# A change to a kernel

A Trainium2 kernel in Tile for eight cores. Each change is traced through the code before it is run; then its result is given, and at the end why.

## The inputs

From the reference program:

~~~python
kernel_name = 'mk_adj_resnorm_d2_adj_64_36567a'
def setup_float32(seed: int = 0):
    np.random.seed(seed)
    _w = jnp.asarray
    def _rec_inputs():
        import jax
        import jax.numpy as jnp
        _gk = jax.random.key(0)
        x = -0.0002928 + 1 * jax.random.normal(jax.random.fold_in(_gk, 1), (8, 2048, 64), jnp.float32)
        _w = (1.0 + jnp.arange(2048, dtype=jnp.float32)) ** -0.5
        _w = _w / _w.mean()
        _pij = jnp.clip(0.00390625 * _w[:, None] * _w[None, :], 0.0, 1.0)
        _a = jax.random.uniform(jax.random.fold_in(_gk, 2), (2048, 2048)) < _pij
        _a = jnp.logical_or(_a, jnp.swapaxes(_a, -1, -2))
        _a = jnp.logical_or(_a, jnp.eye(2048, dtype=bool))
        _af = _a.astype(jnp.float32)
        _af = _af / jnp.maximum(_af.sum(-1, keepdims=True), 1.0)
        adj = _af
        return x, adj
    x, adj = _rec_inputs()
    def _L0_gnn_setup():
        import jax, jax.numpy as jnp
        import numpy as np
        key = jax.random.key(0)
        ks = jax.random.split(key, 5)
        B, N, IN, OUT, K, D = (32, 2048, 64, 64, 3, 16)
        x = jax.random.normal(ks[0], (B, N, IN), dtype=jnp.float32)
        A = jax.random.uniform(ks[1], (N, N), dtype=jnp.float32)
        A = A / jnp.sum(A, axis=-1, keepdims=True)
        embedding = jax.random.normal(ks[2], (N, D), dtype=jnp.float32) * 0.3
        weight = jax.random.normal(ks[3], (D, K, IN, OUT), dtype=jnp.float32) * 0.1
        bias = jax.random.normal(ks[4], (D, OUT), dtype=jnp.float32) * 0.1
        return {'x': x, 'A': A, 'embedding': embedding, 'weight': weight, 'bias': bias}
    _L0_gnn_all = _L0_gnn_setup()
    _L0_gnn_in = {k: v for k, v in _L0_gnn_all.items() if k in ('embedding', 'weight', 'bias', )}
    del _L0_gnn_all
    def _L1_gnn_setup():
        import jax, jax.numpy as jnp
        import numpy as np
        CHEB_K = 3
        EMBED_DIM = 16
        DIM_IN = 64
        DIM_OUT = 64
        key = jax.random.key(0)
        k1, k2, k3, k4, k5 = jax.random.split(key, 5)
        B, N, C, D = (32, 2048, DIM_IN, EMBED_DIM)
        x = jax.random.normal(k1, (B, N, C), dtype=jnp.float32)
        node_embeddings = jax.random.normal(k2, (N, D), dtype=jnp.float32)
        lap = jax.random.normal(k3, (N, N), dtype=jnp.float32) / jnp.sqrt(jnp.float32(N))
        weights_pool = jax.random.normal(k4, (D, CHEB_K + 1, C, DIM_OUT), dtype=jnp.float32) * 0.05
        bias_pool = jax.random.normal(k5, (D, DIM_OUT), dtype=jnp.float32) * 0.05
        return {'x': x, 'node_embeddings': node_embeddings, 'lap': lap, 'weights_pool': weights_pool, 'bias_pool': bias_pool}
    _L1_gnn_all = _L1_gnn_setup()
    _L1_gnn_in = {k: v for k, v in _L1_gnn_all.items() if k in ('node_embeddings', 'weights_pool', 'bias_pool', )}
    del _L1_gnn_all
    return {
        "x": x,
        "adj": adj,
        "L0_gnn_embedding": _L0_gnn_in["embedding"],
        "L0_gnn_weight": _L0_gnn_in["weight"],
        "L0_gnn_bias": _L0_gnn_in["bias"],
        "L1_gnn_node_embeddings": _L1_gnn_in["node_embeddings"],
        "L1_gnn_weights_pool": _L1_gnn_in["weights_pool"],
        "L1_gnn_bias_pool": _L1_gnn_in["bias_pool"],
    }
def setup_inputs():
    return {k: jnp.asarray(v).astype(jnp.bfloat16) for k, v in setup_float32(0).items()}
~~~

## The kernel

This version passes the check below.

~~~python
from concourse import mybir
import concourse.bass as bass
from concourse.libnrt import PhysicalAddress, get_dma_mask_from_physical, logical_to_physical_core_id
from concourse.kernels.custom_comms.operand import DstId, remote_transfer
from concourse.masks import make_identity
BF = mybir.dt.bfloat16
F32 = mybir.dt.float32
ALU = mybir.AluOpType
AF = mybir.ActivationFunctionType
AX = mybir.AxisListType
GROUPS = [list(range(8))]
def input_shard_spec():
    return {}
class Kern:
    def __init__(self, tc, ins, outs, sb, ps):
        self.tc, self.nc, self.ins, self.out, self.sb, self.ps = tc, tc.nc, ins, outs[0], sb, ps
        self.flip = 0
    def evac(self, out, in_, scale=None, eng=None):
        nc = self.nc
        if eng is None:
            self.flip = (self.flip + 1) % 9
            eng = "s" if self.flip % 2 == 0 or self.flip == 1 else "v"
        if eng == "s":
            if scale is None:
                nc.scalar.copy(out, in_)
            else:
                nc.scalar.activation(out=out, in_=in_, func=AF.Copy, scale=scale)
        else:
            if scale is None:
                nc.vector.tensor_copy(out, in_)
            else:
                nc.vector.tensor_scalar(out=out, in0=in_, scalar1=scale, scalar2=None, op0=ALU.mult)
    def mm_bank(self):
        return self.ps.tile([128, 512], F32, name="mmb", tag="mm", bufs=4)
    def mm_bank_bf(self):
        return self.ps.tile([128, 1024], BF, name="mmt", tag="mm", bufs=4)
    def big_bank_bf(self):
        return self.ps.tile([128, 1024], BF, name="bigt", tag="big", bufs=4)
    def big_bank(self):
        return self.ps.tile([128, 512], F32, name="bigb", tag="big", bufs=4)
    def load(self):
        nc, sb, ins = self.nc, self.sb, self.ins
        t = lambda shape, name, dt=BF: sb.tile(shape, dt, name=name)
        self.e_all = t([128, 16, 16], "e_all")
        self.e_own = [t([128, 2, 16], "e_own0"), t([128, 2, 16], "e_own1")]
        self.bias = [t([128, 2, 64], "bias0"), t([128, 2, 64], "bias1")]
        self.a_sb = sb.tile([128, 2, 2048], BF, name="a_sb", tag="apt")
        self.x_all = sb.tile([128, 8192], BF, name="x_all", tag="xall")
        self.xo = sb.tile([128, 8, 2, 64], BF, name="xo")
        self.e_ownB = t([64, 2, 2, 16], "e_ownB")
        e0, e1 = ins["L0_gnn_embedding"], ins["L1_gnn_node_embeddings"]
        W0 = ins["L0_gnn_weight"].rearrange("d k i o -> d (k i) o")
        self.W1 = ins["L1_gnn_weights_pool"].rearrange("d k i o -> d (k i) o")
        xv = self.x_all[:].rearrange("p (b f) -> p b f", b=8)
        sync = nc.sync
        def x_part(b0, b1, eng):
            eng.dma_start(
                out=xv[:, b0:b1], in_=ins["x"][b0:b1].rearrange("b (j t) c -> j b (t c)", t=16)
            )
        def w0a(g):
            sync.dma_start(out=self.wr[32 * g : 32 * g + 16], in_=W0[:, 0:128, :])
        nc.scalar.dma_start(out=self.e_all[:], in_=e1.rearrange("(j t) d -> j t d", t=16))
        x_part(0, 2, nc.scalar)
        pid = nc.sync.partition_id()
        own = bass.ds(pid * 2, 2)
        A = ins["adj"].rearrange("(j t) m -> j t m", t=16)
        for q in range(2):
            sync.dma_start(out=self.a_sb[:, q : q + 1], in_=A[:, bass.ds(pid * 2 + q, 1), :])
        sync.dma_start(out=self.e_own[1][:], in_=e1.rearrange("(j t) d -> j t d", t=16)[:, own, :])
        sync.dma_start(out=self.e_own[0][:], in_=e0.rearrange("(j t) d -> j t d", t=16)[:, own, :])
        x_part(2, 4, sync)
        for g in range(2):
            w0a(g)
        x_part(4, 8, sync)
        for g in range(2, 4):
            w0a(g)
        for jp in range(2):
            sync.dma_start(
                out=self.e_ownB[:, jp], in_=e0.rearrange("(a j t) d -> a j t d", j=2, t=16)[:, jp, own, :]
            )
        sync.dma_start(
            out=self.xo[:], in_=ins["x"].rearrange("b (j t) c -> j b t c", t=16)[:, :, own, :]
        )
        for l, n in ((0, "L0_gnn_bias"), (1, "L1_gnn_bias_pool")):
            for g in range(4):
                sync.dma_start(
                    out=self.bias[l][32 * g : 32 * g + 16], in_=ins[n][:, :].unsqueeze(1).to_broadcast([16, 2, 64])
                )
        for g in range(4):
            for jp in range(2):
                r = 32 * g + 16 * jp
                sync.dma_start(out=self.wrB[r : r + 16, 64 * jp : 64 * jp + 64], in_=W0[:, 128:192, :])
    def load_W1A(self):
        for g in range(4):
            self.nc.sync.dma_start(out=self.wr[32 * g : 32 * g + 16], in_=self.W1[:, 0:128, :])
    def load_W1B(self):
        self.wrB1 = self.sb.tile([128, 128, 64], BF, name="wrB1", tag="wrB")
        for g in range(4):
            self.nc.sync.dma_start(out=self.wrB1[32 * g : 32 * g + 16], in_=self.W1[:, 128:256, :])
    def consts(self):
        nc, sb = self.nc, self.sb
        t = lambda shape, name, dt=BF: sb.tile(shape, dt, name=name)
        self.wr = t([128, 128, 64], "wr")
        wr = self.wr[:].rearrange("p k o -> p (k o)")
        nc.gpsimd.memset(wr[:, 4096:].bitcast(F32), 0.0)
        nc.vector.memset(wr[:, :4096].bitcast(F32), 0.0)
        nc.vector.memset(wr[:, 0 : 64 * 65 : 65], 1.0)
        self.erep = [t([128, 2, 4, 32], "erep0"), t([128, 2, 4, 32], "erep1")]
        for l in (1, 0):
            nc.vector.memset(self.erep[l][:], 0.0)
            nc.vector.memset(self.erep[l][:, :, :, 16:17], 1.0)
        self.ident = t([128, 128], "ident")
        make_identity(nc, self.ident[:])
        self.mhalf = t([128, 128], "mhalf")
        nc.gpsimd.tensor_scalar(out=self.mhalf[:], in0=self.ident[:], scalar1=-0.5, scalar2=None, op0=ALU.mult)
        self.wrB = sb.tile([128, 128, 64], BF, name="wrB", tag="wrB")
        nc.gpsimd.memset(self.wrB[:].rearrange("p k o -> p (k o)").bitcast(F32), 0.0)
        self.xq = [t([128, 4, 2, 128], "xq")]
        self.cmat = t([128, 128], "cmat")
        nc.gpsimd.memset(self.cmat[:], 0.0)
        for q in range(2):
            nc.gpsimd.memset(self.cmat[64 * q : 64 * q + 64, 64 * q : 64 * q + 64], -1.0 / 64)
        nc.gpsimd.tensor_tensor(out=self.cmat[:], in0=self.cmat[:], in1=self.ident[:], op=ALU.add)
        nc.scalar.preload_act_table_set("natural_log_exp_and_others")
        self.eps = t([128, 1], "eps", F32)
        nc.vector.memset(self.eps[:], 1e-5)
        self.P = t([128, 2, 2048], "P")
        self.mx = t([128, 2, 5], "mx", F32)
        self.st = t([128, 2, 4], "smst", F32)
        nc.gpsimd.memset(self.mx[:, :, 4:5], 0.0)
        self.XA = [sb.tile([128, 128, 2, 8], BF, name="XA0", tag="XA"), None]
        self.XB = [sb.tile([128, 64, 2, 2, 8], BF, name="XB0", tag="XB"), None]
        nc.gpsimd.memset(self.XB[0][0:64, :, 1], 0.0)
        nc.gpsimd.memset(self.XB[0][64:128, :, 0], 0.0)
        self.WA = [sb.tile([128, 128, 2, 64], BF, name="WA0", tag="WA"), None]
        self.WB = [t([128, 64, 2, 64], "WB0"), t([128, 128, 2, 64], "WB1")]
        self.AT = t([128, 16, 2, 128], "AT")
        self.eT = [t([128, 2, 128], "eT0"), t([128, 2, 128], "eT1")]
        self.eTB = t([128, 2, 64], "eTB")
        self.yT = [t([128, 8, 32], f"yT{k}") for k in range(4)]
        self.eT_all = t([128, 2048], "eT_all")
    def embed_own(self, l):
        nc = self.nc
        rep = self.erep[l]
        p = self.big_bank_bf()
        for q in range(2):
            nc.tensor.transpose(
                p[:, 128 * q : 128 * q + 128], rep[:, q].rearrange("p g d -> p (g d)"), self.ident[:]
            )
        self.evac(self.eT[l][:].rearrange("p q j -> p (q j)"), p[:, 0:256], eng="s")
    def rep_own(self, l):
        self.nc.vector.tensor_copy(
            self.erep[l][:, :, :, 0:16], self.e_own[l][:].unsqueeze(2).to_broadcast([128, 2, 4, 16])
        )
    def rep_B0(self):
        self.erepB = self.sb.tile([64, 2, 4, 2, 16], BF, name="erepB")
        for q in range(2):
            self.nc.vector.tensor_copy(
                self.erepB[:, q], self.e_ownB[:, :, q].unsqueeze(1).to_broadcast([64, 4, 2, 16])
            )
    def embed_B0(self):
        nc, rep = self.nc, self.erepB
        p = self.mm_bank_bf()
        for q in range(2):
            nc.tensor.transpose(
                p[:, 64 * q : 64 * q + 64], rep[:, q].rearrange("a g j d -> a (g j d)"), self.ident[0:64, 0:64]
            )
        self.evac(self.eTB[:].rearrange("p q a -> p (q a)"), p[:, 0:128], eng="s")
    def embed_all(self):
        nc, sb = self.nc, self.sb
        rep = sb.tile([128, 16, 8, 16], BF, name="erepall", tag="t1all")
        nc.vector.tensor_copy(rep[:], self.e_all[:].unsqueeze(2).to_broadcast([128, 16, 8, 16]))
        for half in range(2):
            p = self.mm_bank_bf()
            for i in range(8):
                nc.tensor.transpose(
                    p[:, 128 * i : 128 * i + 128],
                    rep[:, 8 * half + i].rearrange("p g d -> p (g d)"),
                    self.ident[:],
                )
            self.evac(self.eT_all[:, 1024 * half : 1024 * half + 1024], p[:], eng="v")
    def adj_T(self, q, h, eng):
        p = self.mm_bank_bf()
        pv = p[:].rearrange("p (t j) -> p t j", t=8)
        for t in range(8):
            self.nc.tensor.transpose(pv[:, t], self.a_sb[:, q, 8 * h + t :: 16], self.ident[:])
        self.evac(self.AT[:, 8 * h : 8 * h + 8, q], pv, eng=eng)
    def scores(self, q, gs, bank):
        banks = []
        for g in gs:
            b = bank()
            self.nc.tensor.matmul(
                b[:],
                lhsT=self.eT[1][32 * g : 32 * g + 16, q, :],
                rhs=self.eT_all[32 * g : 32 * g + 16, 512 * g : 512 * g + 512],
                start=True, stop=True, tile_position=(32 * g, 0),
            )
            banks.append(b)
        return banks
    def softmax_max(self, q, gs, banks):
        for g, b in zip(gs, banks):
            self.nc.vector.reduce_max(out=self.mx[:, q, g : g + 1], in_=b[:], axis=AX.X)
    def softmax_shift(self, q):
        nc, st = self.nc, self.st
        nc.vector.reduce_max(out=st[:, q, 0:1], in_=self.mx[:, q], axis=AX.X)
        nc.vector.tensor_scalar(
            out=st[:, q, 0:1], in0=st[:, q, 0:1], scalar1=-1.0, scalar2=None, op0=ALU.mult
        )
        nc.scalar.activation(out=st[:, q, 1:2], in_=st[:, q, 0:1], func=AF.Exp)
    def softmax_exp(self, q, gs, banks):
        for g, b in zip(gs, banks):
            self.nc.scalar.activation(
                out=self.P[:, q, 512 * g : 512 * g + 512], in_=b[:], func=AF.Exp, bias=self.st[:, q, 0:1],
            )
    def softmax_step(self, q, step, kind, i, groups=4):
        gs = (0, 1) if step % 2 == 0 else (2, 3)
        e = "ssss" if step < 2 else "vvvv"
        if step == 2:
            self.softmax_shift(q)
        banks = self.scores(q, gs, self.big_bank)
        copies = self.unit(kind, i + step // 2, groups, e, gs)
        if step < 2:
            self.softmax_max(q, gs, banks)
        else:
            self.softmax_exp(q, gs, banks)
        for c in copies:
            c()
    def softmax_norm(self, q, eng):
        nc, st = self.nc, self.st
        nc.vector.tensor_scalar(
            out=self.P[:, q], in0=self.P[:, q], scalar1=st[:, q, 1:2], scalar2=None,
            op0=ALU.max, op1=ALU.add, accum_out=st[:, q, 2:3],
        )
        nc.vector.reciprocal(st[:, q, 3:4], st[:, q, 2:3])
        eng.tensor_scalar(
            out=self.P[:, q], in0=self.P[:, q], scalar1=st[:, q, 3:4], scalar2=None, op0=ALU.mult
        )
    def apt_T(self, q, h, eng):
        p = self.mm_bank_bf()
        pv = p[:].rearrange("p (t j) -> p t j", t=8)
        for t in range(8):
            m = 128 * (8 * h + t)
            self.nc.tensor.transpose(pv[:, t], self.P[:, q, m : m + 128], self.ident[:])
        return lambda: self.evac(self.PT[:, 8 * h : 8 * h + 8, q], pv, eng=eng)
    def wgen(self, l, raw, W, g, o, eng, rows=16):
        nc = self.nc
        b = self.big_bank()
        for k in range(2):
            nc.tensor.matmul(
                b[:, 256 * k : 256 * k + 256],
                lhsT=raw[32 * g : 32 * g + rows, :, o + k],
                rhs=self.eT[l][32 * g : 32 * g + rows].rearrange("p q j -> p (q j)"),
                start=True, stop=True, tile_position=(32 * g, 0),
            )
        return lambda: self.evac(
            W[:, :, :, o : o + 2].rearrange("p j q o -> p o q j"),
            b[:].rearrange("p (o q j) -> p o q j", o=2, q=2), eng=eng,
        )
    def wgen_B0(self, g, o, eng):
        nc = self.nc
        b = self.big_bank()
        for k in range(4):
            nc.tensor.matmul(
                b[:, 128 * k : 128 * k + 128],
                lhsT=self.wrB[32 * g : 32 * g + 32, :, o + k],
                rhs=self.eTB[32 * g : 32 * g + 32].rearrange("p q a -> p (q a)"),
                start=True, stop=True, tile_position=(32 * g, 0),
            )
        return lambda: self.evac(
            self.WB[0][:, :, :, o : o + 4].rearrange("p a q o -> p o q a"),
            b[:].rearrange("p (o q a) -> p o q a", o=4, q=2), eng=eng,
        )
    def unit(self, kind, i, groups=4, e="svsv", gs=range(4)):
        if kind == "A0":
            es = [self.wgen(0, self.wr, self.WA[0], g % groups, 8 * i + 2 * g, e[g], 17) for g in gs]
        elif kind == "B0":
            es = [self.wgen_B0(g, 16 * i + 4 * g, e[g]) for g in gs]
        elif kind == "B1":
            es = [self.wgen(1, self.wrB1, self.WB[1], g, 8 * i + 2 * g, e[g]) for g in gs]
        else:
            es = [self.wgen(1, self.wr, self.WA[1], g, 8 * i + 2 * g, e[g], 17) for g in gs]
        return es
    def fill(self, n=1):
        for _ in range(n):
            if self.filler:
                self.filler.pop(0)()
    def fill_small(self):
        if self.small:
            self.small.pop(0)()
    def units(self, kind, n0, n1, groups=4):
        return [lambda i=i: self.unit_now(kind, i, groups) for i in range(n0, n1)]
    def unit_now(self, *args):
        for copy_out in self.unit(*args):
            copy_out()
    def own_T(self, l, r0, src, h, eng):
        nc = self.nc
        p = self.mm_bank_bf()
        pv = p[:, 0:512].rearrange("p (k q j) -> p k q j", k=2, q=2)
        for k in range(2):
            for q in range(2):
                nc.tensor.transpose(pv[:, k, q], src(2 * h + k, q), self.ident[:])
        for b2 in range(2):
            dst = self.XA[l][r0 : r0 + 64, :, :, 4 * h : 4 * h + 4].rearrange("c j q (k b) -> c b k q j", b=2)
            self.evac(dst[:, b2], pv[64 * b2 : 64 * b2 + 64], eng=eng)
    def t1_T(self, l, t1, h, eng):
        self.own_T(l, 64, lambda bc, q: t1[:, bc // 2, q, 128 * (bc % 2) : 128 * (bc % 2) + 128], h, eng)
    def x_T(self, l, h, eng):
        self.own_T(l, 0, lambda bc, q: self.xq[l][:, bc, q], h, eng)
    def evac_T(self, dst, r0, bc, pv, scale=None, eng="s"):
        for b2 in range(2):
            self.evac(
                dst[r0 : r0 + 64, :, :, 2 * bc + b2].rearrange("c j q -> c q j"),
                pv[64 * b2 : 64 * b2 + 64], scale=scale, eng=eng,
            )
    def evac_T0(self, bc, pv, scale, eng):
        for jp in range(2):
            for b2 in range(2):
                self.evac(
                    self.XB[0][64 * jp : 64 * jp + 64, :, jp, :, 2 * bc + b2].rearrange("c a q -> c q a"),
                    pv[64 * b2 : 64 * b2 + 64].rearrange("p q (a j) -> p j q a", j=2)[:, jp],
                    scale=scale, eng=eng,
                )
    def natural(self, l, rhs, pieces, fills):
        nc, tc, sb = self.nc, self.tc, self.sb
        t1 = sb.tile([128, 2, 2, 256], BF, name=f"t1own{l}", tag="t1own")
        every = sb.tile([128, 8, 2, 512], BF, name="t1all", tag="t1all")
        w = 256 // pieces
        with tc.collective(replica_groups=GROUPS, shared_outs=[every[:]], sems=2) as cc:
            for h in range(2):
                ps = [self.mm_bank(), self.mm_bank()]
                for z in range(pieces):
                    for t in range(16):
                        if t in (5, 13):
                            self.fill_small()
                        for q in range(2):
                            nc.tensor.matmul(
                                ps[q][:, w * z : w * z + w], lhsT=self.AT[:, t, q], rhs=rhs(h, z, t),
                                start=t == 0, stop=t == 15,
                            )
                        if t == 15 and z == pieces - 1:
                            for q in range(2):
                                self.evac(t1[:, h, q], ps[q][:, 0:256], eng="sv"[q])
                        if (h, z, t) in fills:
                            self.fill()
                self.send(cc, every[:, :, h], t1[:, h].rearrange("p q f -> p (q f)"), cc.sems[h])
        return t1, every
    def send(self, cc, dst, src, sem):
        inc = cc.remote_dma_broadcast_einops(dst, src, remote_sem=sem, repeat="R p f -> S p R f")
        cc.wait_inc(sem, inc, acquire=[dst])
    def hop_T(self, lhs, right, done, bcs, sub=None, fills=(7, 15)):
        nc = self.nc
        for bc in bcs:
            p = self.mm_bank()
            pv = p[:, 0:256].rearrange("p (q j) -> p q j", q=2)
            if sub is not None:
                for q in range(2):
                    nc.tensor.matmul(pv[:, q], lhsT=sub[:, bc, q], rhs=self.mhalf[:], start=q == 0, stop=False)
            for t in range(16):
                nc.tensor.matmul(
                    pv, lhsT=lhs(bc, t), rhs=right[:, t], start=t == 0 and sub is None, stop=t == 15
                )
                if t == 15:
                    done(bc, pv)
                if t in fills:
                    self.fill()
                if t in (3, 11):
                    self.fill_small()
    def apply_bias(self, l):
        nc = self.nc
        for k in range(4):
            g = slice(32 * k, 32 * k + 16)
            nc.tensor.matmul(
                self.y[k][:].rearrange("p (j q n) -> p j q n", q=2, n=8),
                lhsT=self.bias[l][g].rearrange("p q o -> p (q o)"),
                rhs=self.eT[l][g, :, 32 * k : 32 * k + 32]
                .rearrange("p q j -> p j q").unsqueeze(3).to_broadcast([16, 32, 2, 8]),
                start=True, stop=False, tile_position=(32 * k, 0),
            )
    def apply_A(self, l, k):
        for j in range(32):
            J = 32 * k + j
            self.nc.tensor.matmul(
                self.y[k][:, 16 * j : 16 * j + 16],
                lhsT=self.WA[l][:, J].rearrange("p q o -> p (q o)"),
                rhs=self.XA[l][:, J].rearrange("p q b -> p (q b)"),
                start=False, stop=False,
            )
    def apply_B(self, l, k):
        b = self.y[k]
        n = 16 if l == 0 else 32
        w = 512 // n
        for j in range(n):
            J = n * k + j
            self.nc.tensor.matmul(
                b[:, w * j : w * j + w],
                lhsT=self.WB[l][:, J].rearrange("p q o -> p (q o)"),
                rhs=self.XB[l][:, J].rearrange("p j q b -> p (j q b)" if l == 0 else "p q b -> p (q b)"),
                start=False, stop=j == n - 1,
            )
    def copy_y(self, k):
        bv = self.y[k][:].rearrange("p (j q b) -> p q b j", q=2, b=8)
        for q in range(2):
            self.evac(
                self.yT[k][64 * q : 64 * q + 64], bv[64 * q : 64 * q + 64, q], eng="s"
            )
    def apply_ln(self, l, meanwhile=lambda: ()):
        nc, sb = self.nc, self.sb
        if l == 0:
            every = sb.tile([128, 8, 4, 256], BF, name="xall", tag="xall")
        else:
            every = sb.tile([128, 8, 1024], BF, name="ost", tag="wrB")
        res = sb.tile([128, 4, 256], BF, name=f"res{l}", tag="res")
        with self.tc.collective(replica_groups=GROUPS, shared_outs=[every[:]], sems=4 if l else 2) as cc:
            self.y = [self.big_bank() for _ in range(4)]
            self.incs = [0, 0]
            self.apply_bias(l)
            part = None
            for k in range(4):
                self.apply_A(l, k)
                if k:
                    part = self.norm_a(l, k - 1)
                self.apply_B(l, k)
                self.copy_y(k)
                if k:
                    self.norm_b(part)
                    self.norm_c(l, k - 1, part, res, every, cc)
            part = self.norm_a(l, 3)
            then = meanwhile()
            self.norm_b(part)
            self.norm_c(l, 3, part, res, every, cc)
            for f in then:
                f()
            if l == 0:
                for h in range(2):
                    cc.wait_inc(cc.sems[h], self.incs[h], acquire=[every[:, :, 2 * h : 2 * h + 2]])
            else:
                self.gather(cc, every, res)
        return res, every
    def norm_a(self, l, k):
        nc, sb = self.nc, self.sb
        sq = sb.tile([128, 4, 64], BF, name=f"sq{l}{k}", tag=f"sq{k}")
        ss = sb.tile([128, 2, 4], F32, name=f"ss{l}{k}", tag=f"ss{k}")
        p = self.mm_bank()
        for b in range(2):
            for bc in range(4):
                nc.tensor.matmul(
                    p[32 * bc : 32 * bc + 32, 128 * b : 128 * b + 128],
                    lhsT=self.yT[k][:, 2 * bc + b], rhs=self.cmat[:],
                    start=b == 0, stop=b == 1, tile_position=(0, 32 * bc),
                )
        nc.scalar.activation(
            out=sq[:], in_=p[:, 0:256].rearrange("p (a c) -> p a c", c=64), func=AF.Square, scale=0.125
        )
        nc.vector.reduce_sum(out=ss[:, 0], in_=sq[:], axis=AX.X)
        return p, ss
    def norm_b(self, part):
        nc, ss = self.nc, part[1]
        nc.scalar.activation(out=ss[:, 1], in_=ss[:, 0], func=AF.Ln, bias=self.eps[:])
        nc.scalar.activation(out=ss[:, 1], in_=ss[:, 1], func=AF.Exp, scale=-0.5)
    def norm_c(self, l, k, part, res, every, cc):
        p, ss = part
        self.nc.vector.tensor_tensor(
            out=(
                res[:, k].rearrange("p (q b c) -> p b q c", q=2, b=2) if l == 0
                else res[:, k].rearrange("p (b q c) -> p b q c", b=2, q=2)
            ),
            in0=p[:, 0:256].rearrange("p (b q c) -> p b q c", b=2, q=2),
            in1=ss[:, 1].rearrange("p (b q) -> p b q", b=2).unsqueeze(3).to_broadcast([128, 2, 2, 64]),
            op=ALU.mult,
        )
        for bc in range(4) if l == 0 else ():
            self.incs[bc // 2] += cc.remote_dma_broadcast_einops(
                every[32 * k : 32 * k + 32, :, bc], res[32 * bc : 32 * bc + 32, k],
                remote_sem=cc.sems[bc // 2], repeat="R p f -> S p R f",
            )
    def gather(self, cc, every, res):
        nc, tc = self.nc, self.tc
        for arm in tc.SwitchCoreId([mybir.EngineType.Pool, mybir.EngineType.SP]):
            rank = arm.logical % 8
            phys = lambda r: logical_to_physical_core_id(
                arm.logical - rank + r, arm.node_id_4, trn_type="TRN2"
            )
            root = PhysicalAddress.from_phys(phys(0), node_id=arm.node_id_4)
            masks = [get_dma_mask_from_physical(phys(r), phys(0)) for r in range(8)]
            assert arm.pa.phys == phys(rank)
            engines = [1 << e for e in range(16) if masks[rank] >> e & 1]
            eighths = [sum(engines[i::8]) for i in range(8)]
            if rank == 0:
                cc.wait_entry_barrier(synchronizes=[every[:]])
            for k in range(4):
                js = slice(32 * k, 32 * k + 32)
                rows = [res[32 * bc : 32 * bc + 32, k] for bc in range(4)]
                if rank == 0:
                    for bc in range(4):
                        nc.gpsimd.tensor_copy(
                            every[js, 2 * bc : 2 * bc + 2, 0:128], rows[bc].rearrange("p (b f) -> p b f", b=2)
                        )
                    continue
                cc.remote_dma_fused([
                    remote_transfer(
                        dst_ids=[DstId(rid=root.rid, pnc=root.pnc)], dma_engine_mask=eighths[2 * bc + b],
                        remote_sem=cc.sems[k].sem, src=rows[bc][:, 128 * b : 128 * b + 128],
                        dst=every[js, 2 * bc + b, 128 * rank : 128 * rank + 128],
                    )
                    for bc in range(4) for b in range(2)
                ])
            for k in range(4) if rank == 0 else ():
                js = slice(32 * k, 32 * k + 32)
                cc.wait_inc(cc.sems[k], sum(m.bit_count() for m in masks[1:]), acquire=[every[js]])
                nc.sync.dma_start(
                    out=self.out.rearrange("b (j t) c -> j b (t c)", t=16)[js], in_=every[js]
                )
    def run(self):
        nc, sb = self.nc, self.sb
        E = mybir.EngineType
        with self.tc.manual_schedule(engines={E.PE, E.Activation, E.DVE, E.Pool, E.SP}):
            self.consts()
            self.load()
            self.body()
    def body(self):
        nc, sb = self.nc, self.sb
        self.keep_warm(7)
        self.embed_all()
        for q in range(2):
            self.adj_T(q, 0, "s")
            if q:
                for l in range(2):
                    self.rep_own(l)
            self.adj_T(q, 1, "v")
        self.embed_own(0)
        self.embed_own(1)
        for z in range(4):
            nc.gpsimd.tensor_copy(
                self.xq[0][:, z].rearrange("p q (b c) -> p q b c", b=2),
                self.xo[:, 2 * z : 2 * z + 2].rearrange("p b q c -> p q b c"),
            )
        xv = self.x_all[:].rearrange("p (b t c) -> p b t c", b=8, t=16)
        def a0(i, groups=4):
            return lambda: self.unit_now("A0", i, groups)
        def step(q, n, kind, i, groups=4):
            return lambda: self.softmax_step(q, n, kind, i, groups)
        self.small = []
        self.filler = [a0(0, 2), a0(1, 2)] + [step(0, n, "A0", 2) for n in range(4)] + [a0(4), a0(5)]
        t1o, t1 = self.natural(
            0, lambda h, z, t: xv[:, 4 * h : 4 * h + 4, t, :], 1,
            [(h, 0, t) for h in range(2) for t in (3, 7, 11, 15)],
        )
        self.PT = sb.tile([128, 16, 2, 128], BF, name="PT", tag="apt")
        halves = lambda every: lambda bc, t: every[
            :, t // 2, bc // 2, 256 * (t % 2) + 128 * (bc % 2) : 256 * (t % 2) + 128 * (bc % 2) + 128
        ]
        self.rep_B0()
        self.small = [
            lambda: self.x_T(0, 0, "s"), lambda: self.x_T(0, 1, "v"), self.embed_B0,
            lambda: self.t1_T(0, t1o, 0, "s"), lambda: self.t1_T(0, t1o, 1, "v"),
        ]
        self.filler = [a0(6), lambda: (a0(7)(), self.load_W1A())] + self.units("B0", 0, 4) + [
            self.load_W1B, lambda: self.softmax_norm(0, nc.gpsimd)
        ]
        self.hop_T(
            halves(t1), self.AT, lambda bc, pv: self.evac_T0(bc, pv, 2.0, "s"),
            range(4), self.xq[0], (7, 15),
        )
        self.fill(99)
        def warm():
            self.XA[1] = sb.tile([128, 128, 2, 8], BF, name="XA1", tag="XA")
            self.XB[1] = sb.tile([128, 128, 2, 8], BF, name="XB1", tag="XB")
            self.WA[1] = sb.tile([128, 128, 2, 64], BF, name="WA1", tag="WA")
            then = self.unit("A1", 0) + [self.apt_T(0, h, "sv"[h]) for h in range(2)]
            self.keep_warm(3)
            return then
        res, x1 = self.apply_ln(0, warm)
        xn = sb.tile([128, 4, 2, 128], BF, name="xn")
        for bc in range(4):
            for k in range(4):
                nc.sync.dma_start(out=xn[32 * k : 32 * k + 32, bc].rearrange("p q f -> p (q f)"), in_=res[32 * bc : 32 * bc + 32, k])
        self.xq.append(xn)
        def u(i, e="svsv"):
            return lambda: self.unit_now("AB"[i // 8] + "1", i % 8, 4, e)
        u(1)()
        self.filler = [step(1, n, "A1", 2) for n in range(4)] + [u(i) for i in range(4, 8)]
        self.small = [lambda: None, lambda: None, lambda: self.x_T(1, 0, "s"), lambda: self.x_T(1, 1, "v")]
        t1o, t1 = self.natural(
            1, lambda h, z, t: x1[:, t // 2, 2 * h : 2 * h + 2, 128 * (t % 2) : 128 * (t % 2) + 128], 1,
            [(h, 0, t) for h in range(2) for t in (3, 7, 11, 15)],
        )
        self.filler = [
            lambda: None, u(8), u(9), lambda: self.apt_T(1, 0, "v")(), u(10), lambda: self.apt_T(1, 1, "v")(),
        ] + [u(i) for i in range(11, 16)]
        self.small = [
            lambda: self.softmax_norm(1, nc.vector), lambda: self.t1_T(1, t1o, 0, "s"),
            lambda: None, lambda: self.t1_T(1, t1o, 1, "v"),
        ]
        self.hop_T(
            halves(t1), self.AT, lambda bc, pv: self.evac_T(self.XB[1], 0, bc, pv, 2.0, "s"),
            range(4), self.xq[1],
        )
        self.hop_T(
            lambda bc, t: x1[:, t // 2, bc, 128 * (t % 2) : 128 * (t % 2) + 128],
            self.PT, lambda bc, pv: self.evac_T(self.XB[1], 64, bc, pv, eng="s"), range(4),
        )
        self.fill(99)
        self.apply_ln(1)
    def keep_warm(self, n):
        b = self.mm_bank()
        for _ in range(n):
            self.nc.tensor.matmul(
                b[:], lhsT=self.ident[:], rhs=self.ident[:].unsqueeze(1).to_broadcast([128, 4, 128]),
                start=True, stop=True,
            )
def kernel(tc, ins, outs):
    with tc.sbuf_pool(name="sb", bufs=1) as sb, tc.psum_pool(name="ps", bufs=1) as ps:
        Kern(tc, ins, outs, sb, ps).run()
~~~

## The check

Each version is built for the chip and then run in the instruction-level simulator with its race detector on. The run must end, and the outputs must be finite and agree with the reference within bounds. A version can fail by a data race, a semaphore race, a deadlock, NaN or inf, wrong values, a read of memory that it has not written, or a refusal by the build. The simulator fills memory that was never written with NaN and refuses most reads of bytes that still belong to an earlier tile. Tile gives a tile its slot at its first write; tiles of one tag take their slots in the order in which the code first writes them, while other ready work may be reordered; a deadlock over slots is found when the kernel is built. The race detector takes semaphore waits and drains, with what follows from them, as order. Queue order serves between TensorE's matmuls and transposes, except in the row-tile case below; on another engine it does not order a compute instruction's write after an earlier compute instruction's read, whatever the distance. It also counts as data races, when nothing orders them, two engines on one PSUM bank and 32-partition quadrant, reads included; two matmuls from different row tiles of one tiling mode into one bank and quadrant; and two Pool instructions in which different Q7 cores both read or both write the same 16 partitions, the cores being counted from each operand's start partition. A wait on an engine's compute instruction covers its earlier compute instructions. Most reads of SBUF or PSUM bytes last written under another tensor's name are refused, padding included.

## Change 1, to the kernel above

~~~diff
--- before.py
+++ after.py
@@ -102,7 +102,6 @@
         t = lambda shape, name, dt=BF: sb.tile(shape, dt, name=name)
         self.wr = t([128, 128, 64], "wr")
         wr = self.wr[:].rearrange("p k o -> p (k o)")
-        nc.gpsimd.memset(wr[:, 4096:].bitcast(F32), 0.0)
         nc.vector.memset(wr[:, :4096].bitcast(F32), 0.0)
         nc.vector.memset(wr[:, 0 : 64 * 65 : 65], 1.0)
         self.erep = [t([128, 2, 4, 32], "erep0"), t([128, 2, 4, 32], "erep1")]
@@ -113,9 +112,10 @@
         make_identity(nc, self.ident[:])
         self.mhalf = t([128, 128], "mhalf")
         nc.gpsimd.tensor_scalar(out=self.mhalf[:], in0=self.ident[:], scalar1=-0.5, scalar2=None, op0=ALU.mult)
+        nc.gpsimd.memset(wr[:, 4096:].bitcast(F32), 0.0)
         self.wrB = sb.tile([128, 128, 64], BF, name="wrB", tag="wrB")
         nc.gpsimd.memset(self.wrB[:].rearrange("p k o -> p (k o)").bitcast(F32), 0.0)
-        self.xq = [t([128, 4, 2, 128], "xq")]
+        self.xt = [t([128, 8, 2, 2, 64], "xt0"), t([128, 8, 2, 2, 64], "xt1")]
         self.cmat = t([128, 128], "cmat")
         nc.gpsimd.memset(self.cmat[:], 0.0)
         for q in range(2):
@@ -292,20 +292,18 @@
     def unit_now(self, *args):
         for copy_out in self.unit(*args):
             copy_out()
-    def own_T(self, l, r0, src, h, eng):
-        nc = self.nc
+    def own_T(self, l, h):
         p = self.mm_bank_bf()
-        pv = p[:, 0:512].rearrange("p (k q j) -> p k q j", k=2, q=2)
-        for k in range(2):
-            for q in range(2):
-                nc.tensor.transpose(pv[:, k, q], src(2 * h + k, q), self.ident[:])
-        for b2 in range(2):
-            dst = self.XA[l][r0 : r0 + 64, :, :, 4 * h : 4 * h + 4].rearrange("c j q (k b) -> c b k q j", b=2)
-            self.evac(dst[:, b2], pv[64 * b2 : 64 * b2 + 64], eng=eng)
-    def t1_T(self, l, t1, h, eng):
-        self.own_T(l, 64, lambda bc, q: t1[:, bc // 2, q, 128 * (bc % 2) : 128 * (bc % 2) + 128], h, eng)
-    def x_T(self, l, h, eng):
-        self.own_T(l, 0, lambda bc, q: self.xq[l][:, bc, q], h, eng)
+        pv = p[:].rearrange("p (q b j) -> p q b j", q=2, b=4)
+        for q in range(2):
+            for b in range(4):
+                self.nc.tensor.transpose(
+                    pv[:, q, b], self.xt[l][:, 4 * h + b, q].rearrange("p k c -> p (k c)"), self.ident[:]
+                )
+        for q in range(2):
+            self.evac(
+                self.XA[l][:, :, q, 4 * h : 4 * h + 4].rearrange("p j b -> p b j"), pv[:, q], eng="sv"[q]
+            )
     def evac_T(self, dst, r0, bc, pv, scale=None, eng="s"):
         for b2 in range(2):
             self.evac(
@@ -343,7 +341,10 @@
                         if (h, z, t) in fills:
                             self.fill()
                 self.send(cc, every[:, :, h], t1[:, h].rearrange("p q f -> p (q f)"), cc.sems[h])
-        return t1, every
+                nc.gpsimd.tensor_copy(
+                    self.xt[l][:, 4 * h : 4 * h + 4, :, 1], t1[:, h].rearrange("p q (b c) -> p b q c", b=4)
+                )
+        return every
     def send(self, cc, dst, src, sem):
         inc = cc.remote_dma_broadcast_einops(dst, src, remote_sem=sem, repeat="R p f -> S p R f")
         cc.wait_inc(sem, inc, acquire=[dst])
@@ -354,7 +355,7 @@
             pv = p[:, 0:256].rearrange("p (q j) -> p q j", q=2)
             if sub is not None:
                 for q in range(2):
-                    nc.tensor.matmul(pv[:, q], lhsT=sub[:, bc, q], rhs=self.mhalf[:], start=q == 0, stop=False)
+                    nc.tensor.matmul(pv[:, q], lhsT=sub[:, 2 * bc : 2 * bc + 2, q, 0], rhs=self.mhalf[:], start=q == 0, stop=False)
             for t in range(16):
                 nc.tensor.matmul(
                     pv, lhsT=lhs(bc, t), rhs=right[:, t], start=t == 0 and sub is None, stop=t == 15
@@ -529,11 +530,7 @@
             self.adj_T(q, 1, "v")
         self.embed_own(0)
         self.embed_own(1)
-        for z in range(4):
-            nc.gpsimd.tensor_copy(
-                self.xq[0][:, z].rearrange("p q (b c) -> p q b c", b=2),
-                self.xo[:, 2 * z : 2 * z + 2].rearrange("p b q c -> p q b c"),
-            )
+        nc.gpsimd.tensor_copy(self.xt[0][:, :, :, 0], self.xo[:])
         xv = self.x_all[:].rearrange("p (b t c) -> p b t c", b=8, t=16)
         def a0(i, groups=4):
             return lambda: self.unit_now("A0", i, groups)
@@ -541,7 +538,7 @@
             return lambda: self.softmax_step(q, n, kind, i, groups)
         self.small = []
         self.filler = [a0(0, 2), a0(1, 2)] + [step(0, n, "A0", 2) for n in range(4)] + [a0(4), a0(5)]
-        t1o, t1 = self.natural(
+        t1 = self.natural(
             0, lambda h, z, t: xv[:, 4 * h : 4 * h + 4, t, :], 1,
             [(h, 0, t) for h in range(2) for t in (3, 7, 11, 15)],
         )
@@ -551,15 +548,15 @@
         ]
         self.rep_B0()
         self.small = [
-            lambda: self.x_T(0, 0, "s"), lambda: self.x_T(0, 1, "v"), self.embed_B0,
-            lambda: self.t1_T(0, t1o, 0, "s"), lambda: self.t1_T(0, t1o, 1, "v"),
+            lambda: self.own_T(0, 0), self.embed_B0, lambda: self.own_T(0, 1),
+            lambda: self.softmax_norm(0, nc.gpsimd),
         ]
         self.filler = [a0(6), lambda: (a0(7)(), self.load_W1A())] + self.units("B0", 0, 4) + [
-            self.load_W1B, lambda: self.softmax_norm(0, nc.gpsimd)
+            self.load_W1B
         ]
         self.hop_T(
             halves(t1), self.AT, lambda bc, pv: self.evac_T0(bc, pv, 2.0, "s"),
-            range(4), self.xq[0], (7, 15),
+            range(4), self.xt[0], (7, 15),
         )
         self.fill(99)
         def warm():
@@ -570,30 +567,32 @@
             self.keep_warm(3)
             return then
         res, x1 = self.apply_ln(0, warm)
-        xn = sb.tile([128, 4, 2, 128], BF, name="xn")
         for bc in range(4):
             for k in range(4):
-                nc.sync.dma_start(out=xn[32 * k : 32 * k + 32, bc].rearrange("p q f -> p (q f)"), in_=res[32 * bc : 32 * bc + 32, k])
-        self.xq.append(xn)
+                nc.sync.dma_start(
+                    out=self.xt[1][32 * k : 32 * k + 32, 2 * bc : 2 * bc + 2, :, 0].rearrange("p b q c -> p q b c"),
+                    in_=res[32 * bc : 32 * bc + 32, k].rearrange("p (q b c) -> p q b c", q=2, b=2),
+                )
         def u(i, e="svsv"):
             return lambda: self.unit_now("AB"[i // 8] + "1", i % 8, 4, e)
         u(1)()
-        self.filler = [step(1, n, "A1", 2) for n in range(4)] + [u(i) for i in range(4, 8)]
-        self.small = [lambda: None, lambda: None, lambda: self.x_T(1, 0, "s"), lambda: self.x_T(1, 1, "v")]
-        t1o, t1 = self.natural(
+        self.filler = [step(1, n, "A1", 2) for n in range(4)] + [u(4), u(5, "ssss"), u(6), u(7)]
+        self.small = [
+            lambda: None, lambda: None, lambda: self.softmax_norm(1, nc.vector), lambda: self.own_T(1, 0)
+        ]
+        t1 = self.natural(
             1, lambda h, z, t: x1[:, t // 2, 2 * h : 2 * h + 2, 128 * (t % 2) : 128 * (t % 2) + 128], 1,
             [(h, 0, t) for h in range(2) for t in (3, 7, 11, 15)],
         )
-        self.filler = [
-            lambda: None, u(8), u(9), lambda: self.apt_T(1, 0, "v")(), u(10), lambda: self.apt_T(1, 1, "v")(),
-        ] + [u(i) for i in range(11, 16)]
+        nothing = lambda: None
+        self.filler = [u(8), u(9), u(10), nothing, u(11), u(12), nothing, u(13), u(14), nothing, u(15)]
         self.small = [
-            lambda: self.softmax_norm(1, nc.vector), lambda: self.t1_T(1, t1o, 0, "s"),
-            lambda: None, lambda: self.t1_T(1, t1o, 1, "v"),
+            lambda: self.apt_T(1, 0, "v")(), nothing, lambda: self.own_T(1, 1),
+            nothing, nothing, lambda: self.apt_T(1, 1, "v")(),
         ]
         self.hop_T(
             halves(t1), self.AT, lambda bc, pv: self.evac_T(self.XB[1], 0, bc, pv, 2.0, "s"),
-            range(4), self.xq[1],
+            range(4), self.xt[1],
         )
         self.hop_T(
             lambda bc, t: x1[:, t // 2, bc, 128 * (t % 2) : 128 * (t % 2) + 128],
~~~

### Trace

1. The diff in order.
 - `consts`: the Pool memset of `wr[:, 4096:]` moves after `mhalf`. `xq` [128,4,2,128] becomes `xt0` and `xt1`, each [128,8,2,2,64] (b, q, k, c).
 - `own_T`: eight transposes into one "mm" bank, then two copies into `XA[l]` by `"sv"[q]`. `t1_T` and `x_T` go.
 - `natural`: a Pool copy of `t1[:, h]` into `xt[l][..., 1]` after each `send`. Only `every` is returned.
 - `hop_T`: `sub` is read as `sub[:, 2 * bc : 2 * bc + 2, q, 0]`.
 - `body`: one Pool copy of `xo`; sixteen DMAs write `xt[1]` instead of `xn`; the `small` and `filler` lists are reordered and `softmax_norm` moves earlier.

2. Moved memset. Could it meet other bytes of `wr`? The Vector memset covers columns 0..4095, and the strided ones end at 63·65 = 4095. The Pool half starts at 4096. `w0a` in `load` comes later in program order and overwrites rows 32g..32g+15, so Tile makes the DMA wait on both memsets. Row 32g+16 keeps 1.0/0.0 for the 17-row matmuls. Disjoint, and ordered by tile dependencies.

3. Space. New: 2 × 8·2·2·64·2 = 8192 bytes; gone: `xq` 2048 and `xn` 2048. The bytes per partition, with the largest tile per tag:
 - `e_all` 512, `e_own` 128, bias 512, "apt" 8192, "xall" 16384, `xo` 2048, `e_ownB` 128: 27904.
 - `wr` 16384, `erep` 1024, `ident`, `mhalf` and `cmat` 768, "wrB" 16384, small fp32 tiles about 96: 62560.
 - `P` 8192, XA and XB 8192, WA 32768, WB 16384 + 32768, AT 8192: 169056.
 - eT 1024, eTB 256, yT 2048, eT_all 4096, erepB 512: 176992.
 - "t1all" 16384, "t1own" 2048, "res" 2048, sq 2048, ss 128: 199648.
 - `xt` 8192: 207840.

 The Trainium skill's SBUF page gives about 208 KiB usable, 212992 bytes. That leaves about 5150 bytes, less a few for padding. It fits.

4. Layout of `own_T`. `xt[l][:, 4h+b, q]` is [128, 2, 64], merged to 128 contiguous columns: k=0 (x) then k=1 (t1). The transpose puts x on rows 0..63 and t1 on rows 64..127, as the old `r0` of 0 and 64 did. `pv` is 2·4·128 = 1024 bf16, exactly one bank. The copy for q writes `XA[l][:, :, q, 4h:4h+4]` as (b, j), shape [128,4,128] on both sides. For h=1, b=3, batch 7 lands in column 7. The indices agree.

5. Do the two copies in `own_T` make a PSUM bank conflict? q=0 is read by ScalarE and q=1 by VectorE from the same bank and all quadrants. The Trainium skill's PSUM page counts even read against read as a collision, so unordered these would fail. Both reads go through one tile `p`, and Tile serializes any same-bank pair from two engines within a tensor with its own semaphores. `manual_schedule` fixes order, and the code holds no hand-written semaphores for ordinary dependencies, so Tile generates the waits here too. Closed by that tracking; it is the riskiest new access.

6. Pool copy of `t1`. Source `t1[:, h]` [128,2,256] as (b q c), destination `xt[l][:, 4h:4h+4, :, 1]` [128,4,2,64]. For h=1, columns 64b.. of q go to batch 4+b. Layer 0's `rhs` has batches 4h..4h+3 in order; layer 1's has bc 2h and 2h+1 with two batches each, giving the same order. Both operands are bf16 SBUF with three free dims, legal on Pool. The remote DMA also reads `t1`, which is read against read. Both Pool operands start at partition 0, so each Q7 core keeps its own 16 partitions.

7. Could the copy deadlock behind `cc.wait_inc`? The engine that waits is not printed. Taken as Pool: the copy for h=0 then waits for all eight ranks' h=0 sends. Each rank issues that send after its h=0 loop, before PE reaches `own_T(1, 0)` at h=1, t=13. No peer's send depends on another's `own_T` of the same half. No cycle.

8. `xo` copy: `xt[0][:, :, :, 0]` is [128,8,2,64], as is `xo`. In layer 1 the DMA destination rows 32k.., batches 2bc..2bc+1, k=0, are viewed as q b c; the source `res[32bc.., k]` is (q b c) for 256 elements, though `norm_c` with l == 0 writes (q b c) too. Four k times four bc covers all 128 partitions and eight batches. Bytes with k=1 are untouched. Every byte of `xt` is written under its own name before `own_T` reads it.

9. `sub` in `hop_T`: lhsT is now [128, 2, 64], batch step 256 and unit step inside, 128 columns in all. Is this a refusal? Dim 0 is still one row per partition and the two later dims are element steps within the row, which the ISA's step/count pairs express. The output `pv[:, q]` has 128 rows for 128 columns. Column order is b2·64+c, matching `evac_T` and `evac_T0`, and the start flags are unchanged. Printed lhsT operands are two-dimensional, so a builder check cannot be fully excluded, but none is shown.

10. Lists, layer 0. `natural(0)` makes eight fills, finishing steps 0..3. In `hop_T`, small runs `own_T(0,0)` at bc 0 t=3, `embed_B0` at t=11, `own_T(0,1)` at bc 1 t=3, `softmax_norm(0)` at t=11. Filler runs `a0(6)`, `a0(7)` in bc 0 and the first B0 unit at bc 1 t=7, after `embed_B0`. `apt_T(0, h)` comes in `warm`, after the norm.

11. Lists, layer 1. Steps 0..3 of q=1 run at h=0, t=3, 7, 11, 15; `softmax_norm(1)` at h=1, t=5 follows the last exp. `own_T(1,0)` at h=1, t=13 follows the h=0 copy in program order. In the next hop: `apt_T(1,0)` at bc 0 t=3, `own_T(1,1)` at bc 1 t=3, `apt_T(1,1)` at bc 2 t=11, all before the PT hop. Units u(8)..u(15) all appear in eleven fillers against sixteen calls. u(1) and u(4)..u(7), with 2 and 3 in the steps and 0 in `warm`, complete A1.

12. Slots. XA1's first write is in `own_T(1,0)`, after layer 0's `apply_A` in program order. `t1own1` waits for `t1own0`'s last readers, now the Pool copy and sends of `natural(0)`. `own_T` holds one "mm" bank beside two in `natural` or one in `hop_T`, four in all available. No cycle.

13. Weighing: no fault is certain. The riskiest access is the split ScalarE/VectorE evacuation of one bank, closed by Tile's bank ordering; next are the three-dim lhsT and the 5 KiB space margin. The forecast is a pass.

Verdict before the run: it passes the check (chance of passing: 80 in 100).

### Result

The version was refused by the build.

~~~text
AssertionError: matmul: the stationary operand (lhsT) lowers to [[2048, 128], [256, 2], [1, 64]], which must be a [K, M] pattern with exactly one free dimension (got 3 dims including the partition dim); slice or rearrange lhsT so its free dims merge (the compiler back end: "RHS AP can only have one free dimension")
~~~

## Trying a fix

The build allows a matmul's stationary operand one free dimension. In `hop_T`, `lhsT=sub[:, 2 * bc : 2 * bc + 2, q, 0]` reads `xt`, laid out (b, q, k, c). One batch spans 2·2·64 = 256 elements and the partition row 8·256 = 2048, hence `[[2048, 128], [256, 2], [1, 64]]`. The `k` = 1 columns and the other `q` lie between the batches, so the free dims cannot merge. The changed `lhsT` line set this off; the old `sub[:, bc, q]` had 128 contiguous columns. `own_T` needs (k c) contiguous, so a new layout would move the refusal there. This repair gives each subtraction matmul one batch of 64 columns, written to that batch's 64 output rows. This keeps `xt` and adds no tile. The transposes in `own_T` merge to 128 columns already.

~~~diff
--- before.py
+++ after.py
@@ -356,5 +356,9 @@
             if sub is not None:
                 for q in range(2):
-                    nc.tensor.matmul(pv[:, q], lhsT=sub[:, 2 * bc : 2 * bc + 2, q, 0], rhs=self.mhalf[:], start=q == 0, stop=False)
+                    for b in range(2):
+                        nc.tensor.matmul(
+                            pv[64 * b : 64 * b + 64, q], lhsT=sub[:, 2 * bc + b, q, 0], rhs=self.mhalf[:],
+                            start=q == 0, stop=False, tile_position=(0, 64 * b),
+                        )
             for t in range(16):
                 nc.tensor.matmul(
~~~

Each `lhsT` becomes [128, 64] with unit step. Rows 64b..64b+63 match `evac_T` and `evac_T0`. The start at q == 0 clears only that batch's two quadrants, and q == 1 writes other columns, as in `norm_a`. All use the full row range, so no row tiles clash. Space stays at 207840 bytes. New risks are the 64-column tile, printed nowhere else, and a later fault hidden by the refusal. A pass is likely. Chance of passing: 82 in 100.

The patched version was refused by the build.

~~~text
ValueError: Unable to balance aps with more than 3 dims for APs xt1_122 and res0_751 with shapes [32, 2, 2, 64] and [32, 4, 1, 64]; aps [[2048, 32], [128, 2], [256, 2], [1, 64]] and [[1024, 32], [64, 4], [1, 1], [1, 64]]
Generated at kernel.py:576
ant_traceback:   File "test.py", line 546, in test_kernel
_ret = kernel(tc, ins, outs)
File "kernel.py", line 616, in kernel
Kern(tc, ins, outs, sb, ps).run()
File "kernel.py", line 524, in run
self.body()
File "kernel.py", line 576, in body
nc.sync.dma_start(
I-1087:  SP DMACopy wait:S[DVE_88]>=54 wait:S[DMAHW7_88]>=64 out=[sym_ap(xt1_122)] in=[sym_ap(res0_751)] queue=qSPDynamicHW mode=Copy oob_is_err=True cce_op=AluOpType.bypass single_packet=False ant_dge_precooked=False  update:S[DMAHW7_88]+=16 layer=timed_kernel
~~~

### A second try, on top of the first

The first fault is gone: the build now passes the subtraction matmuls and stops at a later line that the refusal had hidden. The DMA into `self.xt[1]` in `body`, added by the change, is refused because its two sides need more than three dims. The destination is [2048, 32], then q with step 128, b with step 256, and c with step 1. Since q is the outer of the two and has the smaller step, they do not merge. The source's 4 blocks of 64 would merge, but must match. The old `xn` row was 256 contiguous elements. A repair must remove one dim per DMA. One DMA per q leaves 32 partitions, 2 batches and 64 columns on both sides, taken from source columns 128q..128q+127, which hold (b c).

~~~diff
--- before.py
+++ after.py
@@ -574,8 +574,9 @@
         for bc in range(4):
             for k in range(4):
-                nc.sync.dma_start(
-                    out=self.xt[1][32 * k : 32 * k + 32, 2 * bc : 2 * bc + 2, :, 0].rearrange("p b q c -> p q b c"),
-                    in_=res[32 * bc : 32 * bc + 32, k].rearrange("p (q b c) -> p q b c", q=2, b=2),
-                )
+                for q in range(2):
+                    nc.sync.dma_start(
+                        out=self.xt[1][32 * k : 32 * k + 32, 2 * bc : 2 * bc + 2, q, 0],
+                        in_=res[32 * bc : 32 * bc + 32, k, 128 * q : 128 * q + 128].rearrange("p (b c) -> p b c", b=2),
+                    )
         def u(i, e="svsv"):
             return lambda: self.unit_now("AB"[i // 8] + "1", i % 8, 4, e)
~~~

Each side now has three dims, 32 by 2 by 64, within the limit that the message names. The 32 DMAs write disjoint bytes and together fill k = 0 of `xt[1]` before `own_T` and `hop_T` read it. No tile grows. Sixteen more DMAs on the sync queue add waits but no cycle. The remaining risk is a later hidden fault, in the order of the Pool copies and bank reads or in the 64-column matmuls when run. A pass is likely. Chance of passing: 83 in 100.

The patched version passed the check.

The run confirms that both operand shapes build and that the outputs agree; it was not run on a chip. The patch cures the fault and keeps `xt`, giving up one matmul per q and one DMA per (bc, k): each becomes two. One DMA per batch would also fit.

## Why change 1 failed

The rule that decides the first refusal comes from the message: the stationary operand must be a [K, M] pattern with exactly one free dimension. Before the change `xq` and `xn` kept two batches side by side for each q, so `sub[:, bc, q]` was one run.

The second refusal has its own rule: the build must balance the two sides of a DMA against each other, and it does not do so above three dims, the partitions included. The same side-by-side layout protected that line, since each old DMA moved one unbroken run per partition. No program is built from a refused version, so nothing reaches a chip.

The trace in hindsight. Step 9 went wrong. It computed the right pattern, "batch step 256 and unit step inside, 128 columns in all", then asked "Is this a refusal?" and closed it with the general rule that later dims are element steps within the row. That rule bounds compute operands in general; it does not say how many free dims a stationary operand may have. The step even noted that a builder check could not be excluded and closed on "none is shown".

The printed code gave a sign: the other matmuls flatten or slice the stationary operand to one free dimension, strided in `raw[32 * g : 32 * g + rows, :, o + k]` and contiguous in `lhsT=self.WA[l][:, J].rearrange("p q o -> p (q o)")`. Step 9's remark that "Printed lhsT operands are two-dimensional" was that sign, left unused.

Step 8 checked which elements the sixteen DMAs of layer 1 move, and rightly, but it never counted the dims that are left once both sides are matched. That is where the second refusal lay. The first try's forecast allowed for a later fault hidden by the refusal, without naming it.

Step 7 left the waiting engine open and took it as Pool. By default `cc.wait_inc` holds no engine, so the Pool copy, which does not touch `every`, is not held by it.

To carry over. When a matmul's `lhsT` or a side of a DMA is moved to a buffer with another layout, write out its step and count pairs. All free dims of the `lhsT` must merge into one (DoubleRow modes apart), and a DMA's two sides, once matched to each other, must come down to at most three dims with the partitions counted; the right elements in the right order are not enough for the build.
